# A change to a kernel

A Trainium2 kernel in raw Bass. Each change is traced through the code before it is run; then its result is given, and at the end why.

## The inputs

From the reference program:

~~~python
kernel_name = 'mk_prb_d1_jaxref_r8_f38f38'
_drawn_inputs = setup_inputs
def setup_inputs(seed: int=0):
    np.random.seed(seed)
    _w = jnp.asarray
    def _L0_attn_setup():
        import jax, jax.numpy as jnp
        import numpy as np
        B, L, D, H = (4, 512, 256, 16)
        HD = D // H
        EPS = 1e-09
        def phi(x):
            return jax.nn.elu(x) + 1.0
        key = jax.random.key(seed)
        k1, k2, k3 = jax.random.split(key, 3)
        x = jax.random.normal(k1, (B, L, D), dtype=jnp.float32)
        W_qkv = jax.random.normal(k2, (3 * D, D), dtype=jnp.float32) * D ** (-0.5)
        W_out = jax.random.normal(k3, (D, D), dtype=jnp.float32) * D ** (-0.5)
        return {'x': x, 'W_qkv': W_qkv, 'W_out': W_out}
    _L0_attn_in = _L0_attn_setup()
    def _L0_ffn_setup():
        import jax, jax.numpy as jnp
        import numpy as np
        HID = 256
        E = 8
        TOP_K = 2
        F = 176
        FS = 352
        SCALE = 2.5
        key = jax.random.key(seed)
        ks = jax.random.split(key, 8)
        s = 0.02
        return {'hidden_states': jax.random.normal(ks[0], (1, 256, HID), jnp.float32), 'w_router': jax.random.normal(ks[1], (HID, E), jnp.float32) * s, 'w_gate': jax.random.normal(ks[2], (E, HID, F), jnp.float32) * s, 'w_up': jax.random.normal(ks[3], (E, HID, F), jnp.float32) * s, 'w_down': jax.random.normal(ks[4], (E, F, HID), jnp.float32) * s, 'ws_gate': jax.random.normal(ks[5], (HID, FS), jnp.float32) * s, 'ws_up': jax.random.normal(ks[6], (HID, FS), jnp.float32) * s, 'ws_down': jax.random.normal(ks[7], (FS, HID), jnp.float32) * s}
    _L0_ffn_in = _L0_ffn_setup()
    _d = {'L0_attn_x': _L0_attn_in['x'], 'L0_attn_W_qkv': _L0_attn_in['W_qkv'], 'L0_attn_W_out': _L0_attn_in['W_out'], 'L0_ffn_w_router': _L0_ffn_in['w_router'], 'L0_ffn_w_gate': _L0_ffn_in['w_gate'], 'L0_ffn_w_up': _L0_ffn_in['w_up'], 'L0_ffn_w_down': _L0_ffn_in['w_down'], 'L0_ffn_ws_gate': _L0_ffn_in['ws_gate'], 'L0_ffn_ws_up': _L0_ffn_in['ws_up'], 'L0_ffn_ws_down': _L0_ffn_in['ws_down']}
    _x0 = _d['L0_attn_x']
    _d['L0_attn_x'] = jax.random.normal(jax.random.fold_in(jax.random.key(seed), 1), (4, 512, 256), dtype=_x0.dtype)
    del _x0
    return _d
def setup_inputs(seed=0):
    import zlib
    import numpy as np
    out = dict(_drawn_inputs(seed))
    spreads = {}
    factors = {'L0_ffn_ws_gate': 2.882,
     'L0_ffn_ws_up': 2.852,
     'L0_ffn_ws_down': 2.846,
     'L0_ffn_w_router': 8.432}
    for name, (base, spread) in spreads.items():
        noise = np.random.default_rng([zlib.crc32(name.encode()), seed]).standard_normal(out[name].shape)
        drawn = base * np.exp(spread * noise) if base else spread * noise
        out[name] = jnp.asarray(drawn.astype(out[name].dtype))
    for name, factor in factors.items():
        out[name] = (out[name] * factor).astype(out[name].dtype)
    return out
~~~

## The kernel

This version passes the check below. Parts that the changes do not touch are left out, as marked.

~~~python
from contextlib import ExitStack
import concourse.bass as bass
from concourse import mybir
F32 = mybir.dt.float32
F32R = mybir.dt.float32r
F16 = mybir.dt.float16
I32 = mybir.dt.int32
ALU = mybir.AluOpType
ACT = mybir.ActivationFunctionType
AX = mybir.AxisListType.X
EARLY = 3
P = 128
T = 2048
D = 256
KD = D // P
NT = T // P
GT = 512
NG = T // GT
TG = GT // P
E = 8
F = 176
FH = F // 2
FS = 352
SCH = [(0, 128), (128, 128), (256, 96)]
NS = 39
SCALE = 2.5
HD_SCALE = 0.25
EPS_LN = 1e-5
EPS_ATT = 1e-9
C_ID, C_TRI, C_DESC, C_RESET, C_THR, C_I40, C_I128, C_TOK, C_END = (
    0, 128, 256, 264, 392, 408, 448, 576, 608)
W_OUT = KD * 3 * D
W_SDN = KD * 2 * FS
W_COLS = W_SDN + 3 * D
EG = KD * 2 * F
ED = 2 * D
B_K, B_V, B_Q, B_PROJ, B_ROUTE = 0, 1, 2, 6, 7
L_OFF, R_OFF, T_OFF, TAB_OFF = 0, 128, 256, 384
W_EQ, W_EK, W_RQ, W_RK, W_NUM, W_P, W_KC, W_KVC, W_SLOTS = range(0, 18, 2)
UNITS = 2 * NG
CHUNKS = 3 * NG
WD = (0, W_OUT, W_OUT + KD * D)
WS = (0, W_SDN, W_SDN + 2 * D, W_COLS)
WS_ROWS = (P, P, SCH[2][1])
def wait_if(eng, s, n):
    if not (isinstance(n, int) and n <= 0):
        eng.wait_ge(s, n)
def proj_bank(n):
    return B_ROUTE if n in (5, 7) else B_PROJ
def build(nc, x, consts, wr, wqkv, wout, wsgu, wsdn_a, wsdn_b, egu, edn, out):
    xn_dram = nc.dram_tensor("xn_rows", (T, D), F32).ap()
    y_dram = nc.dram_tensor("y_rows", (NS * P, D), F32).ap()
    with ExitStack() as ctx:
        def sb(name, shape, dt):
            return ctx.enter_context(nc.sbuf_tensor(name, shape, dt))
        def sem(name):
            return ctx.enter_context(nc.semaphore(name))
        ps = ctx.enter_context(nc.psum_tensor("ps", [P, 8, 512], F32))
# ... lines 59 to 68 left out
        ed_hi = sb("ed_hi", [FH, E * ED], F32R)
        ed_lo = sb("ed_lo", [FH, E * ED], F32R)
        e_raw = sb("e_raw", [P, EG + ED], F32)
        t_hi = sb("t_hi", [P, 4, GT], F32R)
        t_lo = sb("t_lo", [P, 4, GT], F32R)
        work = sb("work", [P, W_SLOTS, GT], F32)
        xg = sb("xg", [P, 4, D], F32)
        cst = sb("cst", [P, C_END], F32)
        ones = sb("ones", [P, P], F32)
        stats = sb("stats", [P, TG, 6], F32)
        mv = sb("mv", [P, NT, 2], F32)
        std = sb("std", [P, NT], F32)
        rz = sb("rz", [P, NT, E], F32)
        rp = sb("rp", [P, NT, E], F32)
        rc = sb("rc", [P, NT, E], F32)
        m1 = sb("m1", [P, NT, E], F32)
        m2 = sb("m2", [P, NT, E], F32)
        small = sb("small", [P, 8, NT], F32)
        wgt = sb("wgt", [P, 2, NT], F32)
        pm_i = sb("pm_i", [P, 2 * NT], I32)
        eps_col = sb("eps_col", [P, 1], F32)
        slot = sb("slot", [P, 2 * NT], F32)
        slot_i = sb("slot_i", [P, 2 * NT], I32)
        pm = sb("pm", [P, 2 * NT], F16)
        jm = sb("jm", [P, 2 * NT], F16)
        hot_mem = sb("hot_mem", [P, 2 * NT * NS], F16)
        tok_i = sb("tok_i", [P, NS], I32)
        etab_f = sb("etab_f", [1, NS], F32)
        etab = sb("etab", [1, NS + 2], I32)
        x_in = [sem(f"x_in{g}") for g in range(NG)]
        cst_in, wr_in, wd_in, ws_in = (sem(n) for n in ("cst_in", "wr_in", "wd_in", "ws_in"))
        e_in = [sem(f"e_in{e}") for e in range(E)]
        xn_out, acc_out = sem("xn_out"), sem("acc_out")
        stat_s, var_ready, std_ready, rstd_ready, xn_ready = (
            sem(n) for n in ("stat_s", "var_ready", "std_ready", "rstd_ready", "xn_ready"))
        tr_ready, xT_hi_ready, xT_lo_ready, logits_ready = (
            sem(n) for n in ("tr_ready", "xT_hi_ready", "xT_lo_ready", "logits_ready"))
        ones_ready, wr_hi_s, wr_lo_s = sem("ones_ready"), sem("wr_hi_s"), sem("wr_lo_s")
        wd_hi_s, wd_lo_s, ws_hi_s, ws_lo_s, e_hi_s, e_lo_s = (
            sem(n) for n in ("wd_hi_s", "wd_lo_s", "ws_hi_s", "ws_lo_s", "e_hi_s", "e_lo_s"))
        k_ready, v_ready, q_ready, k_act, q_act = (
            sem(n) for n in ("k_ready", "v_ready", "q_ready", "k_act", "q_act"))
        phik_s, kv_s, kc_s, kvc_s, phiq_s = (sem(n) for n in ("phik_s", "kv_s", "kc_s", "kvc_s", "phiq_s"))
        den_s, num_s, ln_s, rec_s, out_s, o_hi, o_lo = (
            sem(n) for n in ("den_s", "num_s", "ln_s", "rec_s", "out_s", "o_hi", "o_lo"))
        proj_ready, acc_done = sem("proj_ready"), sem("acc_done")
        rt, z_ready, ez_ready, mask_ready, prefix_ready = (
            sem(n) for n in ("rt", "z_ready", "ez_ready", "mask_ready", "prefix_ready"))
        hot_ready, hot_used, tab_ready, tok_ready, etab_ready, slots_ready = (
            sem(n) for n in ("hot_ready", "hot_used", "tab_ready", "tok_ready", "etab_ready", "slots_ready"))
        gathered = [sem(f"gathered{b}") for b in range(4)]
        xt_ready, xt_hi_s, xt_lo_s, gu_ready, silu_s, h_s = (
            sem(n) for n in ("xt_ready", "xt_hi_s", "xt_lo_s", "gu_ready", "silu_s", "h_s"))
        ht_ready, ht_hi_s, ht_lo_s, y_ready, y_copied = (
            sem(n) for n in ("ht_ready", "ht_hi_s", "ht_lo_s", "y_ready", "y_copied"))
        y_stored = [sem(f"y_stored{b}") for b in range(2)]
        g_ready, u_ready, s_silu, s_h, s_hi, s_lo, down_ready = (
            sem(n) for n in ("g_ready", "u_ready", "s_silu", "s_h", "s_hi", "s_lo", "down_ready"))
        y_in = [sem(f"y_in{b}") for b in range(4)]
        add1, add2, fin_s = sem("add1"), sem("add2"), sem("fin_s")
        lg_ready, lg_copied = sem("lg_ready"), sem("lg_copied")
        def flat(i, n=1):
            return work[:, i:i + n, :].rearrange("p a b -> p (a b)")
        ws_raw = flat(0, 5)[:, 0:W_COLS]
        xn_rows = flat(W_KC, 4).rearrange("p (i d) -> p i d", d=D)
        hotj = hot_mem[:].rearrange("p (i n) -> p i n", n=NS)
        before_hot = hot_mem[:].bitcast(F32)
        tot = before_hot[:, 0:E * NT].rearrange("p (e t) -> p e t", e=E)
        etab_w = before_hot[0:1, E * NT:E * (NT + NS)].rearrange("p (j e) -> p j e", e=E)
        def raw_expert(e):
            if e % 2 == 0 or e == E - 1:
                return e_raw[:, 0:EG], e_raw[0:FH, EG:EG + ED]
            return xg[:].rearrange("p b d -> p (b d)")[:, 0:EG], work[0:FH, W_EQ + 1, :]
        wd_raw = flat(W_NUM, 4)
        lg = work[0:E, W_RQ + 1:W_RK + 2:2, :]
        s_buf = work[:, W_KC, 0:2 * F].rearrange("p (b f) -> p b f", b=2)
        h_buf = work[:, W_KC + 1, 0:2 * F].rearrange("p (b f) -> p b f", b=2)
        y_buf = work[:, W_P, :].rearrange("p (b f) -> p b f", b=2)
        def xt(t, b):
            return t[:, 0, b * D:(b + 1) * D]
        def ht(t, b):
            return t[0:FH, 1, b * D:(b + 1) * D]
        yg = flat(W_KVC, 2).rearrange("p (b d) -> p b d", b=4)
        def s_ring(t, i):
            if i % 6 < 4:
                return t[:, i % 6, :]
            e = (eg_hi, eg_lo)[t is t_lo]
            return e[:, (i % 6 - 4) * GT:(i % 6 - 3) * GT]
        block = ctx.enter_context(nc.Block())
        @block.sync
        def _(sp):
# ... lines 160 to 162 left out
            yv = y_dram.rearrange("(t p) d -> p t d", p=P)
            sp.dma_start(x_acc[:, 0:TG, :], xv[:, 0:TG, :]).then_inc(x_in[0], 16)
            sp.dma_start(cst[:], consts).then_inc(cst_in, 16)
            sp.dma_start(wr_raw[:], wr).then_inc(wr_in, 16)
            for g in range(1, NG):
                sp.dma_start(x_acc[:, g * TG:(g + 1) * TG, :],
                             xv[:, g * TG:(g + 1) * TG, :]).then_inc(x_in[g], 16)
            sp.dma_start(wd_raw[:, 0:W_OUT], wqkv).then_inc(wd_in, 16)
            sp.dma_start(wd_raw[:, W_OUT:W_OUT + KD * D], wout).then_inc(wd_in, 16)
            def expert(e):
                if e >= 2:
                    before = e - 2 if e < E - 1 else e - 1
                    sp.wait_ge(e_hi_s, 2 * before + 2)
                    sp.wait_ge(e_lo_s, 2 * before + 2)
                g, d = raw_expert(e)
                sp.dma_start(g, egu[:, e, :]).then_inc(e_in[e], 16)
                sp.dma_start(d, edn[:, e, :]).then_inc(e_in[e], 16)
            expert(0)
            expert(1)
            for g in range(NG):
                sp.wait_ge(xn_ready, TG * (g + 1))
                sp.dma_start(nv[:, g * TG:(g + 1) * TG, :],
                             xn_rows[:, TG * (g % 2):TG * (g % 2 + 1), :]).then_inc(xn_out, 16)
                if g < NG - 1:
                    sp.wait_ge(xn_out, 16 * (g + 1))
            for e in range(2, E):
                expert(e)
            sp.wait_ge(o_lo, 2 * NG)
            sp.dma_start(ws_raw[:, 0:W_SDN], wsgu).then_inc(ws_in, 16)
            sp.dma_start(ws_raw[:, W_SDN:W_SDN + 2 * D], wsdn_a).then_inc(ws_in, 16)
            sp.dma_start(ws_raw[0:SCH[2][1], W_SDN + 2 * D:W_COLS], wsdn_b).then_inc(ws_in, 16)
            with sp.Fori(0, NS // 2) as j:
                for b in range(2):
                    sp.wait_ge(y_copied, j * 2 + (b + 1))
                    sp.dma_start(yv[:, bass.ds(j * 2 + b, 1), :],
                                 y_buf[:, b:b + 1, :]).then_inc(y_stored[b], 16)
            sp.wait_ge(y_copied, NS)
            sp.dma_start(yv[:, NS - 1:NS, :], y_buf[:, 0:1, :]).then_inc(y_stored[0], 16)
            for g in range(NG):
                for h in range(2):
                    sp.wait_ge(fin_s, 2 * g + h + 1)
                    a = TG * g + 2 * h
                    sp.dma_start(ov[:, a:a + 2, :], x_acc[:, a:a + 2, :]).then_inc(acc_out, 16)
            sp.wait_ge(acc_out, 16 * 2 * NG)
            sp.wait_ge(xn_out, 16 * NG)
        @block.gpsimd
        def _(pool):
            q = nc.gpsimd
            q.memset(ones[:], 1.0).then_inc(ones_ready, 1)
            q.memset(eps_col[:], EPS_ATT).then_inc(ones_ready, 1)
            def low(dst, raw, high, done):
                q.tensor_tensor(dst, raw, high.bitcast(F32), ALU.subtract).then_inc(done, 1)
            q.memset(etab[:], 0).then_inc(ones_ready, 1)
            pool.wait_ge(wr_hi_s, 1)
            low(wr_lo[:], wr_raw[:], wr_hi[:], wr_lo_s)
            def expert_low(u):
                pool.wait_ge(e_hi_s, 2 * u + 2)
                g, d = slice(u * EG, (u + 1) * EG), slice(u * ED, (u + 1) * ED)
                raw_g, raw_d = raw_expert(u)
                low(eg_lo[:, g], raw_g, eg_hi[:, g], e_lo_s)
                low(ed_lo[:, d], raw_d, ed_hi[:, d], e_lo_s)
            def gather(t):
                q.indirect_dma_start(
                    out=xg[:, t % 4, :], out_offset=None, in_=xn_dram,
                    in_offset=bass.IndirectOffsetOnAxis(ap=tok_i[:, t:t + 1], axis=0),
                ).then_inc(gathered[t % 4], 16)
            for h in range(2):
                pool.wait_ge(wd_hi_s, h + 1)
                low(w_lo[:, WD[h]:WD[h + 1]], wd_raw[:, WD[h]:WD[h + 1]], w_hi[:, WD[h]:WD[h + 1]], wd_lo_s)
            for e in range(EARLY):
                expert_low(e)
            def out_low(u):
                pool.wait_ge(o_hi, u + 1)
                low(t_lo[:, u % 4, :], work[:, W_NUM + u % 2, :], t_hi[:, u % 4, :], o_lo)
            for u in range(UNITS):
                c = u % 2
                if u >= 2:
                    out_low(u - 2)
                pool.wait_ge(phiq_s, u + 1)
                pool.wait_ge(kc_s, u + 1)
                if u >= 2:
                    pool.wait_ge(out_s, u - 1)
                q.tensor_tensor(work[:, W_P + c, :], work[:, W_RQ + c, :], work[:, W_KC + c, :],
                                ALU.mult).then_inc(den_s, 1)
                pool.wait_ge(kvc_s, u + 1)
                if u >= 2:
                    pool.wait_ge(o_lo, u - 1)
                q.tensor_tensor(work[:, W_NUM + c, :], work[:, W_RQ + c, :], work[:, W_KVC + c, :],
                                ALU.mult).then_inc(num_s, 1)
                if u + EARLY < E:
                    expert_low(u + EARLY)
                if u == UNITS - 2:
                    pool.wait_ge(tok_ready, 1)
                    pool.wait_ge(xn_out, 16 * NG)
                    for t in range(4):
                        gather(t)
            out_low(UNITS - 2)
            def shared_low(h):
                n = WS_ROWS[h]
                pool.wait_ge(ws_hi_s, h + 1)
                low(w_lo[0:n, WS[h]:WS[h + 1]], ws_raw[0:n, WS[h]:WS[h + 1]], w_hi[0:n, WS[h]:WS[h + 1]], ws_lo_s)
            for t in range(4, NS):
                pool.wait_ge(xt_ready, t - 3)
                gather(t)
                if 8 <= t < 11:
                    shared_low(t - 8)
            for b in range(2):
                pool.wait_ge(y_stored[b], 16 * ((NS + 1 - b) // 2))
            for i in range(NT):
                for k in range(2):
                    b = (2 * i + k) % 4
                    if i >= 2:
# ... lines 275 to 280 left out
        def _(act):
            a = nc.scalar
            def high(dst, raw, done):
                a.activation(dst, raw, ACT.Copy).then_inc(done, 1)
            def sqrt(g):
                act.wait_ge(var_ready, g + 1)
                a.activation(std[:, g * TG:(g + 1) * TG], mv[:, g * TG:(g + 1) * TG, 1],
                             ACT.Sqrt).then_inc(std_ready, 1)
            def xT_high(g):
                for k in range(KD):
                    act.wait_ge(tr_ready, 2 * g + k + 1)
                    high(xT_hi[:, k, g * GT:(g + 1) * GT], ps[:, 3 + (2 * g + k) % 3, :], xT_hi_ready)
            def logits_copy(g):
                act.wait_ge(lg_ready, g + 1)
                if g >= 2:
                    act.wait_ge(logits_ready, g - 1)
                a.activation(lg[:, g % 2, :], ps[0:E, B_PROJ, :], ACT.Copy).then_inc(lg_copied, 1)
            def expert_high(e):
                g, d = slice(e * EG, (e + 1) * EG), slice(e * ED, (e + 1) * ED)
                act.wait_ge(e_in[e], 32)
                raw_g, raw_d = raw_expert(e)
                high(eg_hi[:, g], raw_g, e_hi_s)
                high(ed_hi[:, d], raw_d, e_hi_s)
            def dense_high(h):
                high(w_hi[:, WD[h]:WD[h + 1]], wd_raw[:, WD[h]:WD[h + 1]], wd_hi_s)
# ... lines 306 to 323 left out
            def k_parts(u):
                c, b = u % 2, 3 * (u % 2)
                act.wait_ge(k_ready, u + 1)
                if u >= 2:
                    act.wait_ge(kvc_s, u - 1)
                a.activation(work[:, W_EK + c, :], ps[:, b + B_K, :], ACT.Exp)
                a.activation(work[:, W_RK + c, :], ps[:, b + B_K, :], ACT.Relu).then_inc(k_act, 1)
            def q_parts(u):
                c, b = u % 2, 3 * (u % 2)
                act.wait_ge(q_ready, u + 1)
                if u >= 1:
                    act.wait_ge(phiq_s, u)
                if u >= 2:
                    act.wait_ge(num_s, u - 1)
                a.activation(work[:, W_EQ, :], ps[:, b + B_Q, :], ACT.Exp)
                a.activation(work[:, W_RQ + c, :], ps[:, b + B_Q, :], ACT.Relu).then_inc(q_act, 1)
            def reciprocal(u):
                d = work[:, W_P + u % 2, :]
                act.wait_ge(den_s, u + 1)
                a.activation(d, d, ACT.Ln, bias=eps_col[:, 0:1]).then_inc(ln_s, 1)
                act.wait_ge(ln_s, u + 1)
                a.activation(d, d, ACT.Exp, scale=-1.0).then_inc(rec_s, 1)
            def out_high(u):
                act.wait_ge(out_s, u + 1)
                if u >= 4:
                    act.wait_ge(proj_ready, 2 * ((u - 4) // 2 + 1))
                high(t_hi[:, u % 4, :], work[:, W_NUM + u % 2, :], o_hi)
            a.preload_act_table_set("natural_log_exp_and_others")
            act.wait_ge(ones_ready, 3)
# ... lines 353 to 355 left out
            expert_high(2)
            for u in range(UNITS + 1):
                if 1 <= u < UNITS:
                    k_parts(u)
                if u >= 2:
                    out_high(u - 2)
                if 1 <= u < UNITS:
                    q_parts(u)
                if u == 0:
# ... lines 365 to 370 left out
            def shared_high():
                act.wait_ge(proj_ready, 2 * NG)
                act.wait_ge(ws_in, 48)
                for h in range(3):
                    n = WS_ROWS[h]
                    high(w_hi[0:n, WS[h]:WS[h + 1]], ws_raw[0:n, WS[h]:WS[h + 1]], ws_hi_s)
            def h_high(t, b):
                act.wait_ge(ht_ready, t + 1)
                wait_if(act, y_ready, t - 1)
                high(ht(t_hi, b), ps[0:FH, 4 + b, 0:D], ht_hi_s)
            def x_high(t, b):
                act.wait_ge(xt_ready, t + 1)
                wait_if(act, gu_ready, t - 1)
                high(xt(t_hi, b), ps[:, b, 0:D], xt_hi_s)
            def silu(t, b):
                act.wait_ge(gu_ready, t + 1)
                wait_if(act, h_s, t - 1)
                a.activation(s_buf[:, b, :], ps[:, 2 + b, 0:F], ACT.Silu).then_inc(silu_s, 1)
            def y_copy(t, b, stored):
                act.wait_ge(y_ready, t + 1)
                wait_if(act, y_stored[b], stored)
                a.activation(y_buf[:, b, :], ps[:, 6 + b, 0:D], ACT.Copy).then_inc(y_copied, 1)
            def r_step(j, b, first=False, behind=True, ahead=True):
                t = j * 2 + b
                if ahead:
                    x_high(t + 1, 1 - b)
                silu(t, b)
                if not first:
                    h_high(t - 1, 1 - b)
                if behind:
                    y_copy(t - 2, b, (j - 1) * 16)
# ... lines 402 to 414 left out
            def s_high(i):
                n = SCH[i % 3][1]
                act.wait_ge(s_h, i + 1)
                if i < 6:
                    act.wait_ge(y_ready, NS)
                else:
                    act.wait_ge(down_ready, 2 * ((i - 6) // 3 + 1))
                high(s_ring(t_hi, i)[0:n], work[0:n, 2 + i % 2, :], s_hi)
            act.wait_ge(ws_lo_s, 3)
            for i in range(CHUNKS):
                n = SCH[i % 3][1]
                act.wait_ge(g_ready, i + 1)
                if i >= 2:
                    act.wait_ge(s_h, i - 1)
                a.activation(work[0:n, i % 2, :], ps[0:n, 2 * (i % 2), :], ACT.Silu).then_inc(s_silu, 1)
                if i == 0:
                    y_copy(NS - 1, 0, 16 * (NS // 2))
# ... lines 432 to 435 left out
        def _(dve):
            v = nc.vector
            def low(dst, full, high, done):
                v.tensor_tensor(dst, full, high.bitcast(F32), ALU.subtract).then_inc(done, 1)
            def row_stats(g):
                dve.wait_ge(x_in[g], 16)
                if g:
                    dve.wait_ge(stat_s, 8 * g)
                for i in range(TG):
                    v.bn_stats(stats[:, i, :], x_acc[:, g * TG + i, :]).then_inc(stat_s, 1)
                dve.wait_ge(stat_s, 8 * g + 4)
                for i in range(TG):
                    v.bn_aggr(mv[:, g * TG + i, :], stats[:, i, :]).then_inc(stat_s, 1)
                dve.wait_ge(stat_s, 8 * g + 8)
                var = mv[:, g * TG:(g + 1) * TG, 1]
                v.tensor_scalar(var, var, EPS_LN, None, ALU.add).then_inc(var_ready, 1)
            def normed(g):
                dve.wait_ge(std_ready, g + 1)
                r = std[:, g * TG:(g + 1) * TG]
                v.reciprocal(r, r).then_inc(rstd_ready, 1)
                dve.wait_ge(rstd_ready, g + 1)
                if g >= 2:
                    dve.wait_ge(xn_out, 16 * (g - 1))
                    dve.wait_ge(tr_ready, 2 * (g - 1))
                for i in range(g * TG, (g + 1) * TG):
                    v.tensor_scalar(xn_rows[:, i % 8, :], x_acc[:, i, :], mv[:, i, 0:1], std[:, i:i + 1],
                                    ALU.subtract, ALU.mult).then_inc(xn_ready, 1)
            def xT_low(g):
                for k in range(KD):
                    dve.wait_ge(xT_hi_ready, 2 * g + k + 1)
                    cols = slice(g * GT, (g + 1) * GT)
                    low(xT_lo[:, k, cols], ps[:, 3 + (2 * g + k) % 3, :], xT_hi[:, k, cols], xT_lo_ready)
            row_stats(0)
            row_stats(1)
# ... lines 470 to 480 left out
            def link(ins):
                n_rt[0] += 1
                ins.then_inc(rt, 1)
                dve.wait_ge(rt, n_rt[0])
            def over_e(ap):
                return ap.unsqueeze(2).broadcast_to([P, NT, E])
            logits = ps[:, B_ROUTE, L_OFF:L_OFF + NT * E].rearrange("p (t e) -> p t e", e=E)
            desc = cst[:, C_DESC:C_DESC + E].unsqueeze(1).broadcast_to([P, NT, E])
            mx, sm, p1, p2, c1, ws = (small[:, n, :] for n in range(6))
            def route_logits():
                dve.wait_ge(logits_ready, NG)
                link(v.tensor_reduce(mx, logits, AX, ALU.max))
                v.tensor_tensor(rz[:], logits, over_e(mx), ALU.subtract).then_inc(z_ready, 1)
            def first_max(mask, top):
                link(v.tensor_reduce(top, rp[:], AX, ALU.max))
                link(v.tensor_tensor(rc[:], rp[:], over_e(top), ALU.is_equal))
                link(v.tensor_tensor(rc[:], rc[:], desc, ALU.mult))
                link(v.tensor_reduce(c1, rc[:], AX, ALU.max))
                link(v.tensor_tensor(mask, rc[:], over_e(c1), ALU.is_equal))
            def route_top2():
                dve.wait_ge(ez_ready, 1)
                link(v.tensor_reduce(sm, rz[:], AX, ALU.add))
                link(v.reciprocal(sm, sm))
                link(v.tensor_tensor(rp[:], rz[:], over_e(sm), ALU.mult))
                dve.wait_ge(cst_in, 16)
                first_max(m1[:], p1)
                link(v.scalar_tensor_tensor(out=rp[:], in0=m1[:], scalar=-2.0, in1=rp[:],
                                            op0=ALU.mult, op1=ALU.add))
                first_max(m2[:], p2)
                v.tensor_tensor(rz[:], m1[:], m2[:], ALU.add).then_inc(mask_ready, 1)
                link(v.tensor_tensor(ws, p1, p2, ALU.add))
                link(v.reciprocal(ws, ws))
                for k, pk in enumerate((p1, p2)):
                    link(v.scalar_tensor_tensor(out=wgt[:, k, :], in0=pk, scalar=SCALE, in1=ws,
                                                op0=ALU.mult, op1=ALU.mult))
            def route_slots():
                et = rc[:].rearrange("p t e -> p (t e)").rearrange("p (e t) -> p e t", e=E)
# ... lines 518 to 520 left out
                link(v.tensor_copy(et, ps[:, B_ROUTE, T_OFF:T_OFF + NT * E].rearrange("p (t e) -> p e t", e=E)))
                link(v.tensor_tensor_scan(rp[:].rearrange("p t e -> p (t e)"), cst[:, C_RESET:C_RESET + NT * E],
                                          rc[:].rearrange("p t e -> p (t e)"), 0.0, ALU.mult, ALU.add))
                thr = cst[:, C_THR:C_THR + NT].unsqueeze(1).broadcast_to([P, E, NT])
                link(v.tensor_tensor(tot[:, :, 0:NT], cum[:, :, NT - 1:NT].broadcast_to([P, E, NT]), thr, ALU.is_gt))
                link(v.tensor_reduce(small[:, 6, 0:E], tot[:, :, 0:NT], AX, ALU.add))
                dve.wait_ge(ones_ready, 3)
                link(v.tensor_tensor_scan(small[:, 6, E:2 * E], one, small[:, 6, 0:E], 0.0, ALU.mult, ALU.add))
                link(v.tensor_tensor(small[:, 7, 0:E], small[:, 6, E:2 * E], small[:, 6, 0:E], ALU.subtract))
                link(v.tensor_scalar(small[:, 7, 0:E], small[:, 7, 0:E], float(P), None, ALU.mult))
                link(v.tensor_tensor(rp[:].rearrange("p t e -> p (t e)"), rp[:].rearrange("p t e -> p (t e)"),
                                     rc[:].rearrange("p t e -> p (t e)"), ALU.subtract))
                link(v.tensor_tensor(cum, cum, small[:, 7, 0:E].unsqueeze(2).broadcast_to([P, E, NT]), ALU.add))
                before = ps[:, B_ROUTE, R_OFF:R_OFF + NT * E].rearrange("p (t e) -> p t e", e=E)
                link(v.tensor_tensor(rc[:], before, cum.rearrange("p e t -> p t e"), ALU.add))
                for k, m in enumerate((m1, m2)):
                    link(v.tensor_tensor(m[:], m[:], rc[:], ALU.mult))
                    link(v.tensor_reduce(slot[:, k * NT:(k + 1) * NT], m[:], AX, ALU.add))
                v.tensor_copy(slot_i[:], slot[:]).then_inc(slots_ready, 1)
                dve.wait_ge(slots_ready, 1)
                link(v.tensor_scalar(pm_i[:], slot_i[:], P - 1, None, ALU.bitwise_and))
                link(v.tensor_copy(pm[:], pm_i[:]))
                link(v.tensor_tensor(jm[:], slot[:], pm[:], ALU.subtract))
                link(v.tensor_scalar(jm[:], jm[:], 1.0 / P, None, ALU.mult))
                j40 = cst[0:1, C_I40:C_I40 + NS].unsqueeze(2).broadcast_to([1, NS, E])
                ends = small[0:1, 6, E:2 * E].unsqueeze(1).broadcast_to([1, NS, E])
                link(v.tensor_tensor(etab_w[:], j40, ends, ALU.is_ge))
                link(v.tensor_reduce(etab_f[:], etab_w[:], AX, ALU.add))
                v.tensor_scalar(etab[:, 2:NS + 2], etab_f[:], float(E - 1), None, ALU.min).then_inc(etab_ready, 1)
            hotp = xg[:].rearrange("p b d -> p (b d)").bitcast(F16).rearrange("p (i s) -> p i s", s=P)
            def route_hot(k):
                if k == 0:
                    dve.wait_ge(e_lo_s, 2 * (E - 2))
                    i40 = cst[:, C_I40:C_I40 + NS].unsqueeze(1).broadcast_to([P, 2 * NT, NS])
                    link(v.tensor_tensor(hotj[:], jm[:].unsqueeze(2).broadcast_to([P, 2 * NT, NS]), i40, ALU.is_equal))
                    tok = cst[:, C_TOK:C_TOK + 2 * NT].unsqueeze(2).broadcast_to([P, 2 * NT, NS])
                    link(v.tensor_tensor(hotj[:], hotj[:], tok, ALU.mult))
                else:
                    dve.wait_ge(hot_used, 1)
                i128 = cst[:, C_I128:C_I128 + P].unsqueeze(1).broadcast_to([P, NT, P])
                v.tensor_tensor(hotp, pm[:, k * NT:(k + 1) * NT].unsqueeze(2).broadcast_to([P, NT, P]), i128,
                                ALU.is_equal).then_inc(hot_ready, 1)
            def route_table():
                dve.wait_ge(hot_used, 2)
                v.tensor_copy(tok_i[:], ps[:, B_ROUTE, TAB_OFF:TAB_OFF + NS]).then_inc(tok_ready, 1)
            def keys(u):
                c, b = u % 2, 3 * (u % 2)
                ek, rk = work[:, W_EK + c, :], work[:, W_RK + c, :]
                kc, kvc = work[:, W_KC + c, :], work[:, W_KVC + c, :]
                dve.wait_ge(k_act, u + 1)
                v.scalar_tensor_tensor(out=rk, in0=ek, scalar=1.0, in1=rk, op0=ALU.min,
                                       op1=ALU.add).then_inc(phik_s, 1)
                dve.wait_ge(phik_s, u + 1)
                dve.wait_ge(v_ready, u + 1)
                v.tensor_tensor(ek, rk, ps[:, b + B_V, :], ALU.mult).then_inc(kv_s, 1)
                if u >= 2:
                    dve.wait_ge(den_s, u - 1)
                else:
                    dve.wait_ge(xn_out, 16 * NG)
                one = ones[:, 0:1].broadcast_to([P, GT])
                v.tensor_tensor_scan(kc, one, rk, 0.0, ALU.mult,
                                     ALU.add).then_inc(kc_s, 1)
                dve.wait_ge(kv_s, u + 1)
                if u >= 2:
                    dve.wait_ge(num_s, u - 1)
                v.tensor_tensor_scan(kvc, one, ek, 0.0, ALU.mult,
                                     ALU.add).then_inc(kvc_s, 1)
            def queries(u):
                c = u % 2
                rq = work[:, W_RQ + c, :]
                dve.wait_ge(q_act, u + 1)
                v.scalar_tensor_tensor(out=rq, in0=work[:, W_EQ, :], scalar=1.0, in1=rq, op0=ALU.min,
                                       op1=ALU.add).then_inc(phiq_s, 1)
            def divided(u):
                n = work[:, W_NUM + u % 2, :]
                dve.wait_ge(rec_s, u + 1)
                dve.wait_ge(num_s, u + 1)
                v.tensor_tensor(n, n, work[:, W_P + u % 2, :], ALU.mult).then_inc(out_s, 1)
            def out_low(u):
                dve.wait_ge(o_hi, u + 1)
                low(t_lo[:, u % 4, :], work[:, W_NUM + u % 2, :], t_hi[:, u % 4, :], o_lo)
            def add_proj(n):
                dve.wait_ge(proj_ready, n + 1)
                two = x_acc[:, 2 * n:2 * n + 2, :].rearrange("p a b -> p (a b)")
                v.scalar_tensor_tensor(out=two, in0=ps[:, proj_bank(n), :], scalar=HD_SCALE, in1=two, op0=ALU.mult,
                                       op1=ALU.add).then_inc(acc_done, 1)
            dve.wait_ge(ones_ready, 3)
            keys(0)
            queries(0)
            route_logits()
            for u in range(UNITS + 2):
                if 1 <= u < UNITS:
                    keys(u)
                if u >= 4:
                    add_proj(u - 4)
                if 1 <= u < UNITS:
                    queries(u)
                if 1 <= u <= UNITS:
                    divided(u - 1)
                if u == 0:
                    route_top2()
                if u == 2:
                    route_slots()
                if u == 3:
                    route_hot(0)
                if u == 4:
                    route_hot(1)
                if u == 6:
                    route_table()
            def h_low(t, b):
                dve.wait_ge(ht_hi_s, t + 1)
                low(ht(t_lo, b), ps[0:FH, 4 + b, 0:D], ht(t_hi, b), ht_lo_s)
            def x_low(t, b):
                dve.wait_ge(xt_hi_s, t + 1)
                low(xt(t_lo, b), ps[:, b, 0:D], xt(t_hi, b), xt_lo_s)
            def hidden(t, b):
                dve.wait_ge(silu_s, t + 1)
                wait_if(dve, ht_ready, t - 1)
                v.tensor_tensor(h_buf[:, b, :], s_buf[:, b, :], ps[:, 2 + b, F:2 * F], ALU.mult).then_inc(h_s, 1)
            def r_step(j, b, first=False, behind=True, ahead=True):
                t = j * 2 + b
                if ahead:
                    x_low(t + 1, 1 - b)
                hidden(t, b)
                if not first:
                    h_low(t - 1, 1 - b)
            out_low(UNITS - 1)
            x_low(0, 0)
            r_step(0, 0, first=True, behind=False)
            r_step(0, 1, behind=False)
            for n in range(6, 8):
                add_proj(n)
            with dve.Fori(1, NS // 2) as j:
                for b in range(2):
                    r_step(j, b)
            r_step(NS // 2, 0, ahead=False)
            h_low(NS - 1, 0)
            def s_hidden(i):
                n = SCH[i % 3][1]
                dve.wait_ge(s_silu, i + 1)
                dve.wait_ge(u_ready, i + 1)
                if i >= 2:
                    dve.wait_ge(s_lo, i - 1)
                v.tensor_tensor(work[0:n, 2 + i % 2, :], work[0:n, i % 2, :], ps[0:n, 2 * (i % 2) + 1, :],
                                ALU.mult).then_inc(s_h, 1)
            def s_low(i):
                n = SCH[i % 3][1]
                dve.wait_ge(s_hi, i + 1)
                low(s_ring(t_lo, i)[0:n], work[0:n, 2 + i % 2, :], s_ring(t_hi, i)[0:n], s_lo)
            def add_routed(i):
                for k in range(2):
                    b = (2 * i + k) % 4
                    dve.wait_ge(y_in[b], 16 * (i // 2 + 1))
                    if k:
                        dve.wait_ge(add1, i + 1)
                    v.scalar_tensor_tensor(out=x_acc[:, i, :], in0=yg[:, b, :], scalar=wgt[:, k, i:i + 1],
                                           in1=x_acc[:, i, :], op0=ALU.mult,
                                           op1=ALU.add).then_inc((add1, add2)[k], 1)
            def add_shared(n):
                dve.wait_ge(down_ready, n + 1)
                dve.wait_ge(add2, 2 * n + 2)
                two = x_acc[:, 2 * n:2 * n + 2, :].rearrange("p a b -> p (a b)")
                g, h = n // 2, n % 2
                v.tensor_tensor(two, two, ps[:, 4 + 2 * (g % 2) + h, :], ALU.add).then_inc(fin_s, 1)
            for i in range(CHUNKS + 1):
# ... lines 686 to 692 left out
                if i in (5, 8):
                    g = i // 3 - 1
                    add_shared(2 * g)
                    add_shared(2 * g + 1)
            for n in range(2 * NG - 4, 2 * NG):
                add_shared(n)
        @block.tensor
        def _(pe):
            t_ = nc.tensor
            def three(out_ap, ws_, xs_, start, stop):
                t_.matmul(out_ap, ws_[0], xs_[0], start=start, stop=False)
                t_.matmul(out_ap, ws_[0], xs_[1], start=False, stop=False)
                return t_.matmul(out_ap, ws_[1], xs_[0], start=False, stop=stop)
            def rows_to_columns(g):
                for k in range(KD):
                    if 2 * g + k >= 3:
                        pe.wait_ge(xT_lo_ready, 2 * g + k - 2)
                    for i in range(TG):
                        if k == 0:
                            pe.wait_ge(xn_ready, g * TG + i + 1)
                        mm = t_.transpose(ps[:, 3 + (2 * g + k) % 3, i * P:(i + 1) * P],
                                          xn_rows[:, (g * TG + i) % 8, k * P:(k + 1) * P], cst[:, C_ID:C_ID + P])
                    mm.then_inc(tr_ready, 1)
            def logits(g):
                pe.wait_ge(xT_lo_ready, 2 * g + 2)
                if g:
                    pe.wait_ge(lg_copied, g)
                cols = slice(g * GT, (g + 1) * GT)
                for k in range(KD):
                    e8 = slice(k * E, (k + 1) * E)
                    mm = three(ps[0:E, B_PROJ, :], (wr_hi[:, e8], wr_lo[:, e8]),
                               (xT_hi[:, k, cols], xT_lo[:, k, cols]), k == 0, k == KD - 1)
                mm.then_inc(lg_ready, 1)
            def logits_to_rows(g):
                pe.wait_ge(lg_copied, g + 1)
                for i in range(TG):
                    t = g * TG + i
                    mm = t_.transpose(ps[:, B_ROUTE, L_OFF + t * E:L_OFF + (t + 1) * E],
                                      lg[:, g % 2, i * P:(i + 1) * P], cst[0:E, C_ID:C_ID + E])
                mm.then_inc(logits_ready, 1)
            pe.wait_ge(cst_in, 16)
            def qkv(u):
                g, c, b = u // 2, u % 2, 3 * (u % 2)
                cols = slice(g * GT, (g + 1) * GT)
                for bank, part, read, done in ((B_K, 2, k_act, k_ready), (B_V, 4, kv_s, v_ready),
                                               (B_Q, 0, q_act, q_ready)):
                    if u >= 2:
                        pe.wait_ge(read, u - 1)
                    for k in range(KD):
                        w = slice(k * 3 * D + (part + c) * P, k * 3 * D + (part + c + 1) * P)
                        mm = three(ps[:, b + bank, :], (w_hi[:, w], w_lo[:, w]),
                                   (xT_hi[:, k, cols], xT_lo[:, k, cols]), k == 0, k == KD - 1)
                    mm.then_inc(done, 1)
            def project(n):
                g = n // 2
                pe.wait_ge(o_lo, 2 * g + 2)
                pe.wait_ge(wd_lo_s, 2)
                if n == 5:
                    pe.wait_ge(tok_ready, 1)
                elif n:
                    pe.wait_ge(acc_done, n - n // 6)
                for i in range(2):
                    cols = slice((2 * (n % 2) + i) * P, (2 * (n % 2) + i + 1) * P)
                    for c in range(KD):
                        s = (2 * g + c) % 4
                        w = slice(W_OUT + c * D, W_OUT + (c + 1) * D)
                        mm = three(ps[:, proj_bank(n), i * D:(i + 1) * D], (t_hi[:, s, cols], t_lo[:, s, cols]),
                                   (w_hi[:, w], w_lo[:, w]), c == 0, c == KD - 1)
                mm.then_inc(proj_ready, 1)
            def prefix():
                pe.wait_ge(mask_ready, 1)
                pe.wait_ge(ones_ready, 3)
                mask = rz[:].rearrange("p t e -> p (t e)")
                t_.matmul(ps[:, B_ROUTE, R_OFF:R_OFF + NT * E], cst[:, C_TRI:C_TRI + P], mask, start=True, stop=True)
                t_.matmul(ps[:, B_ROUTE, T_OFF:T_OFF + NT * E], ones[:], mask, start=True,
                          stop=True).then_inc(prefix_ready, 1)
            def table(k):
                hotp = xg[:].rearrange("p b d -> p (b d)").bitcast(F16).rearrange("p (i s) -> p i s", s=P)
                pe.wait_ge(hot_ready, k + 1)
                for i in range(NT):
                    mm = t_.matmul(ps[:, B_ROUTE, TAB_OFF:TAB_OFF + NS], hotp[:, i, :], hotj[:, k * NT + i, :],
                                   start=(k == 0 and i == 0), stop=(k == 1 and i == NT - 1))
                mm.then_inc(hot_used, 1)
# ... lines 776 to 789 left out
            logits_to_rows(3)
            for u in range(UNITS):
                if u == 1:
                    pe.wait_ge(xT_lo_ready, 2 * NG)
                if u:
                    qkv(u)
# ... lines 796 to 803 left out
            def x_turn(t, b4, count):
                b = b4 % 2
                pe.wait_ge(gathered[b4], count)
                for k in range(KD):
                    mm = t_.transpose(ps[:, b, k * P:(k + 1) * P], xg[:, b4, k * P:(k + 1) * P],
                                      cst[:, C_ID:C_ID + P])
                mm.then_inc(xt_ready, 1)
            def gate_up(t, b, e):
                pe.wait_ge(xt_lo_s, t + 1)
                for k in range(KD):
                    w = bass.ds(e * EG + k * 2 * F, 2 * F)
                    xs = slice(b * D + k * P, b * D + (k + 1) * P)
                    mm = three(ps[:, 2 + b, 0:2 * F], (t_hi[:, 0, xs], t_lo[:, 0, xs]),
                               (eg_hi[:, w], eg_lo[:, w]), k == 0, k == KD - 1)
                mm.then_inc(gu_ready, 1)
            def h_turn(t, b):
                pe.wait_ge(h_s, t + 1)
                for k in range(2):
                    mm = t_.transpose(ps[0:FH, 4 + b, k * P:(k + 1) * P], h_buf[:, b, k * FH:(k + 1) * FH],
                                      cst[:, C_ID:C_ID + P])
                mm.then_inc(ht_ready, 1)
            def down(t, b, e):
                pe.wait_ge(ht_lo_s, t + 1)
                for k in range(2):
                    w = bass.ds(e * ED + k * D, D)
                    hs = slice(b * D + k * P, b * D + (k + 1) * P)
                    mm = three(ps[:, 6 + b, 0:D], (t_hi[0:FH, 1, hs], t_lo[0:FH, 1, hs]),
                               (ed_hi[:, w], ed_lo[:, w]), k == 0, k == 1)
                mm.then_inc(y_ready, 1)
            def experts_of(j, n=4):
                return nc.values_load_multi_w_load_instructions(
                    etab[0:1, bass.ds(j * 4, n + 2)], engines=[pe.engine], min_val=0, max_val=E - 1,
                    skip_runtime_bounds_check_because="a count of experts, capped at E - 1 when it was made")[1]
            def r_turn(j, n=4, first=False, last=False):
# ... lines 838 to 851 left out
                return e[n:]
            pe.wait_ge(kv_s, UNITS)
            pe.wait_ge(q_act, UNITS)
            x_turn(0, 0, 16)
            project(4)
# ... lines 857 to 863 left out
            def s_gate_up(i):
                g, (m0, n) = i // 3, SCH[i % 3]
                cols = slice(g * GT, (g + 1) * GT)
                for half, done in ((0, g_ready), (1, u_ready)):
                    if i >= 2:
                        pe.wait_ge((s_silu, s_h)[half], i - 1)
                    for k in range(KD):
                        w = slice(k * 2 * FS + half * FS + m0, k * 2 * FS + half * FS + m0 + n)
                        mm = three(ps[0:n, 2 * (i % 2) + half, :], (w_hi[:, w], w_lo[:, w]),
                                   (xT_hi[:, k, cols], xT_lo[:, k, cols]), k == 0, k == KD - 1)
                    mm.then_inc(done, 1)
# ... lines 875 to 915 left out
    def rows(w, k):
        return w.reshape(k, w.shape[0] // k, w.shape[1]).transpose(1, 0, 2).reshape(w.shape[0] // k, -1)
# ... lines 918 to 932 left out
def kernel(**inputs):
    import numpy as np
    import concourse.bacc as bacc
    from concourse.bass_utils import run_bass_kernel_spmd
    nc = bacc.Bacc("TRN2", target_bir_lowering=False, num_devices=1)
    arrays = {n: np.ascontiguousarray(v) for n, v in laid_out({k: np.asarray(v) for k, v in inputs.items()}).items()}
    args = [nc.dram_tensor(n, v.shape, F32, kind="ExternalInput").ap() for n, v in arrays.items()]
    out = nc.dram_tensor("out", (T, D), F32, kind="ExternalOutput").ap()
    build(nc, *args, out)
    r = run_bass_kernel_spmd(nc, [arrays], core_ids=[0])
    return r.results[0]["out"].reshape(4, T // 4, D)
~~~

## The check

Each version is built for the chip and then run in the instruction-level simulator with its race detector on. The run must end, and the outputs must be finite and agree with the reference within bounds. A version can fail by a data race, a semaphore race, a deadlock, NaN or inf, wrong values, a read of memory that it has not written, or a refusal by the build. The simulator fills memory that was never written with NaN and refuses most reads of bytes that still belong to an earlier tile.

## Change 1, to the kernel above

~~~diff
--- before.py
+++ after.py
@@ -81,7 +81,7 @@
         rz = sb("rz", [P, NT, E], F32)
         rp = sb("rp", [P, NT, E], F32)
         rc = sb("rc", [P, NT, E], F32)
-        m1 = sb("m1", [P, NT, E], F32)
+        m1_mem = sb("m1", [P, NT * E], F32)
         m2 = sb("m2", [P, NT, E], F32)
         small = sb("small", [P, 8, NT], F32)
         wgt = sb("wgt", [P, 2, NT], F32)
@@ -126,11 +126,14 @@
             sem(n) for n in ("g_ready", "u_ready", "s_silu", "s_h", "s_hi", "s_lo", "down_ready"))
         y_in = [sem(f"y_in{b}") for b in range(4)]
         add1, add2, fin_s = sem("add1"), sem("add2"), sem("fin_s")
+        o_lo_last = sem("o_lo_last")
         lg_ready, lg_copied = sem("lg_ready"), sem("lg_copied")
         def flat(i, n=1):
             return work[:, i:i + n, :].rearrange("p a b -> p (a b)")
         ws_raw = flat(0, 5)[:, 0:W_COLS]
         xn_rows = flat(W_KC, 4).rearrange("p (i d) -> p i d", d=D)
+        m1 = m1_mem[:].rearrange("p (t e) -> p t e", e=E)
+        c16 = m1_mem[:].bitcast(F16)[:, 0:C_END - C_I40]
         hotj = hot_mem[:].rearrange("p (i n) -> p i n", n=NS)
         before_hot = hot_mem[:].bitcast(F32)
         tot = before_hot[:, 0:E * NT].rearrange("p (e t) -> p e t", e=E)
@@ -187,7 +190,8 @@
                     sp.wait_ge(xn_out, 16 * (g + 1))
             for e in range(2, E):
                 expert(e)
-            sp.wait_ge(o_lo, 2 * NG)
+            sp.wait_ge(o_lo, UNITS - 3)
+            sp.wait_ge(o_lo_last, 3)
             sp.dma_start(ws_raw[:, 0:W_SDN], wsgu).then_inc(ws_in, 16)
             sp.dma_start(ws_raw[:, W_SDN:W_SDN + 2 * D], wsdn_a).then_inc(ws_in, 16)
             sp.dma_start(ws_raw[0:SCH[2][1], W_SDN + 2 * D:W_COLS], wsdn_b).then_inc(ws_in, 16)
@@ -236,7 +240,7 @@
                 low(t_lo[:, u % 4, :], work[:, W_NUM + u % 2, :], t_hi[:, u % 4, :], o_lo)
             for u in range(UNITS):
                 c = u % 2
-                if u >= 2:
+                if 2 <= u < UNITS - 1:
                     out_low(u - 2)
                 pool.wait_ge(phiq_s, u + 1)
                 pool.wait_ge(kc_s, u + 1)
@@ -244,6 +248,8 @@
                     pool.wait_ge(out_s, u - 1)
                 q.tensor_tensor(work[:, W_P + c, :], work[:, W_RQ + c, :], work[:, W_KC + c, :],
                                 ALU.mult).then_inc(den_s, 1)
+                if u == UNITS - 1:
+                    break
                 pool.wait_ge(kvc_s, u + 1)
                 if u >= 2:
                     pool.wait_ge(o_lo, u - 1)
@@ -254,9 +260,10 @@
                 if u == UNITS - 2:
                     pool.wait_ge(tok_ready, 1)
                     pool.wait_ge(xn_out, 16 * NG)
-                    for t in range(4):
-                        gather(t)
-            out_low(UNITS - 2)
+                    gather(0)
+                    gather(1)
+            gather(2)
+            gather(3)
             def shared_low(h):
                 n = WS_ROWS[h]
                 pool.wait_ge(ws_hi_s, h + 1)
@@ -550,14 +557,15 @@
             hotp = xg[:].rearrange("p b d -> p (b d)").bitcast(F16).rearrange("p (i s) -> p i s", s=P)
             def route_hot(k):
                 if k == 0:
+                    link(v.tensor_copy(c16, cst[:, C_I40:C_END]))
                     dve.wait_ge(e_lo_s, 2 * (E - 2))
-                    i40 = cst[:, C_I40:C_I40 + NS].unsqueeze(1).broadcast_to([P, 2 * NT, NS])
+                    i40 = c16[:, 0:NS].unsqueeze(1).broadcast_to([P, 2 * NT, NS])
                     link(v.tensor_tensor(hotj[:], jm[:].unsqueeze(2).broadcast_to([P, 2 * NT, NS]), i40, ALU.is_equal))
-                    tok = cst[:, C_TOK:C_TOK + 2 * NT].unsqueeze(2).broadcast_to([P, 2 * NT, NS])
+                    tok = c16[:, C_TOK - C_I40:C_TOK - C_I40 + 2 * NT].unsqueeze(2).broadcast_to([P, 2 * NT, NS])
                     link(v.tensor_tensor(hotj[:], hotj[:], tok, ALU.mult))
                 else:
                     dve.wait_ge(hot_used, 1)
-                i128 = cst[:, C_I128:C_I128 + P].unsqueeze(1).broadcast_to([P, NT, P])
+                i128 = c16[:, C_I128 - C_I40:C_I128 - C_I40 + P].unsqueeze(1).broadcast_to([P, NT, P])
                 v.tensor_tensor(hotp, pm[:, k * NT:(k + 1) * NT].unsqueeze(2).broadcast_to([P, NT, P]), i128,
                                 ALU.is_equal).then_inc(hot_ready, 1)
             def route_table():
@@ -598,7 +606,7 @@
                 v.tensor_tensor(n, n, work[:, W_P + u % 2, :], ALU.mult).then_inc(out_s, 1)
             def out_low(u):
                 dve.wait_ge(o_hi, u + 1)
-                low(t_lo[:, u % 4, :], work[:, W_NUM + u % 2, :], t_hi[:, u % 4, :], o_lo)
+                low(t_lo[:, u % 4, :], work[:, W_NUM + u % 2, :], t_hi[:, u % 4, :], o_lo_last)
             def add_proj(n):
                 dve.wait_ge(proj_ready, n + 1)
                 two = x_acc[:, 2 * n:2 * n + 2, :].rearrange("p a b -> p (a b)")
@@ -608,15 +616,23 @@
             keys(0)
             queries(0)
             route_logits()
-            for u in range(UNITS + 2):
-                if 1 <= u < UNITS:
+            for u in range(UNITS):
+                if 1 <= u:
                     keys(u)
-                if u >= 4:
+                if 4 <= u:
                     add_proj(u - 4)
-                if 1 <= u < UNITS:
+                if 1 <= u:
                     queries(u)
-                if 1 <= u <= UNITS:
+                if u == UNITS - 1:
+                    out_low(u - 2)
+                if 1 <= u:
                     divided(u - 1)
+                if u == UNITS - 1:
+                    dve.wait_ge(phiq_s, UNITS)
+                    dve.wait_ge(kvc_s, UNITS)
+                    dve.wait_ge(o_lo_last, 1)
+                    v.tensor_tensor(work[:, W_NUM + 1, :], work[:, W_RQ + 1, :], work[:, W_KVC + 1, :],
+                                    ALU.mult).then_inc(num_s, 1)
                 if u == 0:
                     route_top2()
                 if u == 2:
@@ -644,8 +660,12 @@
                 hidden(t, b)
                 if not first:
                     h_low(t - 1, 1 - b)
+            out_low(UNITS - 2)
+            add_proj(4)
+            divided(UNITS - 1)
+            add_proj(5)
+            x_low(0, 0)
             out_low(UNITS - 1)
-            x_low(0, 0)
             r_step(0, 0, first=True, behind=False)
             r_step(0, 1, behind=False)
             for n in range(6, 8):
@@ -745,7 +765,9 @@
                     mm.then_inc(done, 1)
             def project(n):
                 g = n // 2
-                pe.wait_ge(o_lo, 2 * g + 2)
+                pe.wait_ge(o_lo, min(2 * g + 2, UNITS - 3))
+                if g >= 2:
+                    pe.wait_ge(o_lo_last, 2 * g - 3)
                 pe.wait_ge(wd_lo_s, 2)
                 if n == 5:
                     pe.wait_ge(tok_ready, 1)
~~~

### Trace

1. The hunks in diff order.
 - `m1` becomes a [P, NT, E] view of `m1_mem` [P, 128] F32; `c16` is an F16 view of the same bytes.
 - New semaphore `o_lo_last`.
 - sync: the wait before the `ws_raw` loads becomes `o_lo >= 5` and `o_lo_last >= 3`.
 - gpsimd: `out_low(u-2)` only for u = 2..6; the loop breaks at u = 7 after the `den_s` product; gathers 0 and 1 stay at u = 6, 2 and 3 follow the loop; final `out_low(6)` is removed.
 - vector: `route_hot` makes and reads `c16`; `out_low` counts `o_lo_last`; the loop ends at u = 7 with `out_low(5)`, `divided(6)` and the `W_NUM + 1` product; the tail is reordered.
 - tensor: `project` waits on `o_lo` and `o_lo_last`.

2. Sizes. `C_END - C_I40` = 608 - 408 = 200 halves = 400 bytes; `m1_mem` is 512 bytes per partition, 256 halves. Offsets: 0..38 for i40, 40..167 for i128, 168..199 for tok. All fit. The m1 size does not grow.

3. Do other uses of `m1` still work? `first_max(m1[:], p1)`, `in0=m1[:]`, `m[:]` in `enumerate((m1, m2))` index an AP of shape [P, NT, E] with `[:]`. That is ordinary slicing of an AP, as `hotj[:]` already does. Closed.

4. Is `m1` dead when `c16` is written? `route_slots` at u = 2 makes its last printed use, `link(v.tensor_reduce(slot..., m[:]))`, each with a `rt` wait. `route_hot(0)` runs at u = 3 on the same engine. The tensor engine reads `rz`, not `m1`. The left-out lines of `route_slots` are three at its start. The write of `c16` lies after all of these, each awaited. Closed.

5. Are the F16 constants exact and written first? Source `cst[:, C_I40:C_END]` was awaited by `cst_in` in `route_top2`. Iotas up to 38 and 127 are exact. Token numbers: two matmuls per table sum hotp times hotj with F16; `hotj` was already F16, so tok was already rounded on write to F16. Tokens to 2047 are exact in F16 (11 significant bits). `tok` has 32 columns, 168 to 199. Columns 39 or 447 as padding are either written by the whole-tile load of `cst`; if the constants held a large value there the cast could overflow, but column 39 is unread. The VectorE computes in fp32 internally, so comparison results equal the old. `link` orders the copy with the readers; i128 in k = 0 and k = 1 also follows. Closed.

6. The product loop on gpsimd, with `o_lo` counts. Pool runs `out_low(u-2)` at u = 2..6, that is units 0..4, giving `o_lo` = 5 = UNITS - 3. Inside u = 6: `wait_ge(o_lo, 5)` after `out_low(4)`: met. For u = 7 nothing waits on `o_lo` now. Semaphore mixing: `o_lo` only from Pool, `o_lo_last` only from DVE (units 5, 6, 7, total 3). No mixed increments.

7. Removed waits at u = 7 on Pool: `kvc_s >= 8`, `o_lo >= 6`. The DVE replacement waits `phiq_s >= 8`, `kvc_s >= 8`, `o_lo_last >= 1`. It writes `W_NUM + 1`. Prior users of that slot: unit 5. `divided(5)` wrote it in place at DVE u = 6, read by `out_high(5)` on ACT and `out_low(5)` on DVE. `out_low(5)` awaited `o_hi >= 6`, so ACT has finished; `o_lo_last >= 1` confirms the read. Good.

8. `num_s` increments: Pool 7 (units 0..6), DVE 1 (unit 7). Can a wait be met by a different increment? Waits on `num_s`: `q_parts(u)` waits u-1, max 6 at u = 7. `keys(7)` waits `num_s >= 6`. `divided(6)` waits 7, `divided(7)` waits 8. The DVE increment occurs after `divided(6)` on the DVE queue, whose wait is `num_s >= 7`, so Pool's seven are done when DVE adds. ACT `q_parts(7)` waits 6: could DVE's increment come before that wait passes? DVE waited for `phiq_s >= 8`, which follows `q_act >= 8`, which follows that ACT wait. Ordered. The wait for 8 needs all eight. Closed.

9. `divided(6)` at DVE u = 7: waits `rec_s >= 7`, needing ACT `reciprocal(6)`, `den_s >= 7` from Pool u = 6. `rec_s` placement lies in left-out ACT lines (365 to 370); presumably `reciprocal(u-1)` follows `q_parts(u)`. The old DVE loop had the same sequence `queries(7)`, `divided(6)`, so only the new `out_low(5)` before it needs attention: it needs `o_hi >= 6`, ACT's `out_high(5)` at ACT u = 7, before `q_parts(7)`. `queries(7)` already needs `q_act >= 8`, which is after `out_high(5)`. No new blocking. `out_high(5)` waits `proj_ready >= 2`: project 0 and 1, needing `o_lo >= 2`. Fine.

10. `t_lo` slots: `out_low(5)` writes slot 1, last read by project 0 and 1 (units 0, 1). `o_hi >= 6` follows ACT's `proj_ready >= 2`. `out_low(6)` slot 2: `out_high(6)` waits `proj_ready >= 4`; same for unit 7, slot 3. Closed for the DVE, since its wait is on `o_hi`.

11. Is the split `o_hi >= n` safe? `o_hi` is only from ACT. `e_lo_s`: Pool `expert_low(u+3)` for u = 0..4 covers e 3..7; u = 7's expert was absent. Break loses nothing there. The gathers at u = 6 wait `tok_ready` and `xn_out`. xg buffer: hot table lives in xg; `tok_ready` follows `hot_used` 2. Gathers 2 and 3 after the loop come later than before only. Expert odd raws use xg; 1, 3, 5 lie there, done before `route_hot(0)` via `e_lo_s >= 12`. Gather t = 4 waits `xt_ready >= 1`.

12. Would Pool's delay of gathers 2, 3 produce a cycle? Pool u = 7 waits `phiq_s >= 8`, `kc_s >= 8`, `out_s >= 6`. DVE: `keys(7)` waits `den_s >= 6`, `num_s >= 6`; `out_s >= 6` is `divided(5)` at DVE u = 6. `route_table` at u = 6 precedes `keys(7)`, and Pool u = 6 waits `tok_ready`. None waits on gathers 2 or 3. Closed.

13. Project waits. n = 0,1: `o_lo >= 2`; 2,3: 4; 4,5: min(6,5) = 5 and `o_lo_last >= 1`; 6,7: 5 and `o_lo_last >= 3`. Units 4, 5 for g = 2; 6, 7 for g = 3. `o_lo_last` rises 5, 6, 7 in DVE order, each awaited value correct. project(4) needs `acc_done >= 4`; project(5) `tok_ready`; project(6) `acc_done >= 5`; project(7) `acc_done >= 6` (7 - 1). With PE order project 4, 5, 6, 7 and add order 4, 5, 6, 7.

14. The DVE tail order: old loop u = 8 had `add_proj(4)`, `divided(7)`; u = 9 `add_proj(5)`; then `out_low(7)`, `x_low(0,0)`. New: `out_low(6)`, `add_proj(4)`, `divided(7)`, `add_proj(5)`, `x_low(0,0)`, `out_low(7)`. Check each for blocking. `out_low(6)` needs `o_hi >= 7`, ACT `out_high(6)` at ACT u = 8: needs `out_s >= 7` (done) and `proj_ready >= 4`. project(2), (3) need `o_lo >= 4` and `acc_done` 2 and 3; done by `add_proj` at u = 4..7 (0..3, `add_proj(3)` itself waits `proj_ready >= 4`). ACT's own order before `out_high(6)`: `reciprocal(6)` presumably, done for `divided(6)`. Good. `add_proj(4)` waits `proj_ready >= 5`: project(4) needs `kv_s >= 8`, `q_act >= 8`, `x_turn(0,0,16)` with gather 0 and `o_lo_last >= 1`: all available.

15. `divided(7)` needs `rec_s >= 8`, from `reciprocal(7)` on ACT; unit 7 `den_s` comes from Pool. ACT might place it in u = 8 after `out_high(6)`; no DVE step beyond `out_low(6)` is needed. `add_proj(5)` needs project(5): bank `B_ROUTE`, `tok_ready`; PE lines 857 to 863 are left out, but the old DVE order also had it before `x_low` and `out_low(7)`, so PE must issue project(5) without needing them. Closed.

16. `x_low(0,0)` ahead of `out_low(7)`: it needs `xt_hi_s >= 1`, ACT `x_high(0,0)`, which waits `xt_ready >= 1`. On ACT the order of `x_high(0,0)` and `out_high(7)` is in left-out lines 402 to 414. If `out_high(7)` comes first, it needs `out_s >= 8` from `divided(7)`, earlier on DVE, and `proj_ready >= 4`. If `x_high` comes first, the move suits it. Neither needs DVE `out_low(7)` unless ACT waits on it. Does `x_high(0,0)`'s write of `t_hi` slot 0 conflict? `xt(t, b)` is `t[:, 0, ...]`, slot 0, which held unit 4, read by project 4 and 5. `x_low(0,0)` writes `t_lo` slot 0 cols 0..255: it must follow project 4, which reads those columns (project 5 reads cols 256..511). DVE awaited `proj_ready >= 6` in `add_proj(5)`. Good. For `t_hi` slot 0, ACT is unchanged.

17. Slot 1 is used by `ht`: `h_low(0,·)` writes `t_lo` slot 1, unit 5, also read by project 5; covered. Pool's old `out_low(4)` write of slot 0 precedes PE's read by `o_lo >= 5`, so `x_low` after PE is ordered by it.

18. `work` reuse. `y_buf` is `W_P` (slot 10), read by `divided(6)`; `s_buf` is slot 12 = `W_KC`, `h_buf` slot 13 = `W_KC + 1`. Pool's last read of slot 13 is the u = 7 `den_s` product; slot 12's is u = 6. `hidden(0,0)` writes `h_buf` after `divided(7)`, which awaited `rec_s >= 8`, after `den_s >= 8`. `silu(0,0)` on ACT writes slot 12 after `gu_ready`; `den_s` for it was awaited by `reciprocal(7)`. `yg` is slots 14, 15 = `W_KVC`, filled by gathers at the end of Pool: slot 15 is now read by DVE in the unit 7 product. Pool waits for `y_stored`, which follows `y_copied`, hence `h_s` and DVE's later in-order work past `divided(7)` with `num_s >= 8`. Closed.

19. sync's `ws_raw` covers slots 0..4 of 512: `W_COLS` = 1408 + 768 = 2176 columns, slots 0..4. `W_RQ` = 4, so slot 4 is `W_RQ + 0`, read last by Pool at u = 6 (`num_s` 7). Slot 5 (`W_RQ + 1`), read by DVE, is outside. Slots 0..3: EQ (0), 1 is the expert raw, EK 2, 3. Slot 3 is read by `keys(7)` on DVE for the `kvc` scan; sync waits `o_lo_last >= 3`, after all DVE work. Slot 1: expert 5's low read on Pool. Old wait on `o_lo` 8 implied Pool finished its product loop; new `o_lo >= 5` covers Pool through `out_low(4)` at u = 6, start of the body. Pool's u = 6 `num_s` product reads slot 4 afterwards; `o_lo_last >= 3` implies DVE passed `num_s >= 7`, hence complete. `expert_low(5)` is Pool u = 2, before. `expert_low(7)` uses `e_raw`. Closed. ACT writes of slots 0 and 2 feed DVE waits.

20. Slot 9 (`W_NUM + 1`) and 8: used later? `wd_raw` was `flat(W_NUM, 4)`, slots 8..11, earlier only. Pool's first write of `W_NUM` waits for `kvc_s >= 1`, which comes after PE's `qkv(0)`, hence after the `wd` low that it reads, and after DVE's `xn_out` wait in `keys(0)`. The DVE write of slot 9 is at the very end. Closed.

21. DVE same-engine hazards: the unit 7 product reads `rq` written by `queries(7)` (waits `phiq_s >= 8`) and `kvc` (waits `kvc_s >= 8`); `divided(7)` waits `num_s >= 8`. `out_low(6)` reads `W_NUM + 0`, written by `divided(6)`, with `o_hi >= 7` following `out_s >= 7`. `t_lo` slot 2 from Pool's unit 2: that write precedes the PE read. `hot_mem`, `c16` have `rt` waits. `t_hi` `bitcast(F32)` reads by DVE match existing ones. The float32r output on DVE is already used in `x_low`.

22. `s_low` and ring slots 2, 3 of `t_lo` much later wait through `s_hi`, after `y_ready >= NS`; `shared_high` awaits `proj_ready >= 8`. `out_low(7)` writing slot 3 after `x_low` is awaited by project(6) with 3. PE may issue project(6) before r-turns; `out_low(7)` needs only `o_hi >= 8`, available if ACT issues `out_high(7)` without a later DVE step. Its ACT wait chain needs `divided(7)`. ACT's u loop reaches UNITS, so its `out_high(u-2)` ends at 6; `out_high(7)` sits in left-out lines. The old DVE queue put `out_low(7)` before `x_low(0,0)`; if `x_high(0,0)` comes before or after `out_high(7)`, both are issued before any `r_step`, since DVE's old order blocked on `o_hi` 8 first.

23. Weighing: no printed place breaks. The riskiest access is the DVE write of `work[:, W_NUM + 1, :]` with a shared `num_s`; it is closed by `dve.wait_ge(o_lo_last, 1)` and by the `num_s >= 7` wait in `divided(6)`. The residual risk lies in left-out ACT and PE lines. The forecast is a pass.

Verdict before the run: it passes the check (chance of passing: 85 in 100).

### Result

The version passed the check.

## Why change 1 passed

A near version failed with a semaphore race:

~~~text
SemaphoreRace: DVE (I-1195) increments semaphore 152:o_lo from 5 to 6 and is not ordered after Pool (I-237)'s wait for it >= 5, which can be met by Pool (I-230) (incremented it to 5) and also by this update: on hardware the wait may pass after either.
~~~

From that version to this one:

~~~diff
--- before.py
+++ after.py
@@ -127,4 +127,5 @@
         y_in = [sem(f"y_in{b}") for b in range(4)]
         add1, add2, fin_s = sem("add1"), sem("add2"), sem("fin_s")
+        o_lo_last = sem("o_lo_last")
         lg_ready, lg_copied = sem("lg_ready"), sem("lg_copied")
         def flat(i, n=1):
@@ -190,5 +191,6 @@
             for e in range(2, E):
                 expert(e)
-            sp.wait_ge(o_lo, 2 * NG)
+            sp.wait_ge(o_lo, UNITS - 3)
+            sp.wait_ge(o_lo_last, 3)
             sp.dma_start(ws_raw[:, 0:W_SDN], wsgu).then_inc(ws_in, 16)
             sp.dma_start(ws_raw[:, W_SDN:W_SDN + 2 * D], wsdn_a).then_inc(ws_in, 16)
@@ -605,5 +607,5 @@
             def out_low(u):
                 dve.wait_ge(o_hi, u + 1)
-                low(t_lo[:, u % 4, :], work[:, W_NUM + u % 2, :], t_hi[:, u % 4, :], o_lo)
+                low(t_lo[:, u % 4, :], work[:, W_NUM + u % 2, :], t_hi[:, u % 4, :], o_lo_last)
             def add_proj(n):
                 dve.wait_ge(proj_ready, n + 1)
@@ -629,5 +631,5 @@
                     dve.wait_ge(phiq_s, UNITS)
                     dve.wait_ge(kvc_s, UNITS)
-                    dve.wait_ge(o_lo, u - 1)
+                    dve.wait_ge(o_lo_last, 1)
                     v.tensor_tensor(work[:, W_NUM + 1, :], work[:, W_RQ + 1, :], work[:, W_KVC + 1, :],
                                     ALU.mult).then_inc(num_s, 1)
@@ -764,5 +766,7 @@
             def project(n):
                 g = n // 2
-                pe.wait_ge(o_lo, 2 * g + 2)
+                pe.wait_ge(o_lo, min(2 * g + 2, UNITS - 3))
+                if g >= 2:
+                    pe.wait_ge(o_lo_last, 2 * g - 3)
                 pe.wait_ge(wd_lo_s, 2)
                 if n == 5:
~~~

The fragile point is the move of the last `out_low` calls from Pool to DVE. Pool runs units 0 to 4, which bring `o_lo` to 5. At u = 6 it waits `pool.wait_ge(o_lo, u - 1)`, also 5.

In the near version, DVE's `out_low(5)` counted on `o_lo` as well. The message shows it: DVE raises `o_lo` from 5 to 6 without being ordered after Pool's wait for 5. DVE's printed waits up to there reach no further than `num_s` of 6 from Pool's product loop, directly in `keys(7)` and through `q_parts(7)`. Pool gives that count at u = 5, before both the increment to 5 and the wait in question. The first DVE wait that needs Pool's u = 6 `num_s` product is `num_s` of 7 in `divided(6)`, which comes after `out_low(5)`.

Passing `o_lo_last` to `low` in DVE's `out_low` closes this. Pool alone raises `o_lo`, and DVE alone raises `o_lo_last`. The readers are split to match: sync waits for 5 and 3, `project` waits `min(2 * g + 2, UNITS - 3)` and, for g of 2 and 3, `o_lo_last` of 1 and 3, and the slot 9 product waits `dve.wait_ge(o_lo_last, 1)`.

The rule comes from the message: an increment that could meet a wait without being counted by it must be ordered after the wait or after the increments that the wait counted. `num_s` keeps two writers but obeys it, because DVE's product follows `divided(6)` and, through `phiq_s` of 8, ACT's `num_s` wait in `q_parts(7)`.

The trace in hindsight. The forecast was right. Step 6 decides it, with "`o_lo` only from Pool, `o_lo_last` only from DVE"; step 8 does the same for `num_s`.

Three phrases are false. Step 5 says "two matmuls per table": each `table(k)` call issues `NT` = 16 matmuls, 32 in all over k = 0 and 1; the exactness of the F16 values does not rest on that count. Step 19 says "after all DVE work": `o_lo_last` of 3 follows only `out_low(7)`, and the `r_step`, `s_low` and `add_shared` work comes later. Step 20 says "The DVE write of slot 9 is at the very end": `divided(7)` writes slot 9 again, and the routed and shared phases follow.

Steps 9, 14, 15, 16 and 22 lean on left-out ACT or PE lines. The pass settles, for the simulator, that their order neither hangs nor races; nothing was run on a chip.

To carry over. When part of a loop's work moves to another engine, list each wait on its completion semaphore and check that every increment from the new engine that could meet a wait without being counted by it is ordered after that wait, ordered after the increments that the wait counts, or counted on its own semaphore.
